# A change to a kernel

A Trainium2 kernel in raw Bass. Each change is traced through the code before it is run; then its result is given, and at the end why.

## The inputs

From the reference program:

~~~python
kernel_name = 'mk_gps_d1_gnn_r8_b77f11'
~~~

The reference program's inputs, by name, type and shape:

~~~text
x: float32 [1250, 768]
src: int32 [41250]
dst: int32 [41250]
L0_gnn_W1: float32 [768, 2048]
L0_gnn_att_src1: float32 [4, 512]
L0_gnn_att_dst1: float32 [4, 512]
L0_gnn_b1: float32 [2048]
L0_gnn_W2: float32 [2048, 768]
L0_gnn_att_src2: float32 [1, 768]
L0_gnn_att_dst2: float32 [1, 768]
L0_gnn_b2: float32 [768]
L0_mix_qkv_w: float32 [2304, 768]
L0_mix_qkv_b: float32 [2304]
L0_mix_proj_w: float32 [768, 768]
L0_mix_proj_b: float32 [768]
L0_mix_rf: float32 [256, 96]
L0_ffn_Wg: float32 [768, 4]
L0_ffn_bg: float32 [4]
L0_ffn_Wge: float32 [4, 768, 8]
L0_ffn_bge: float32 [4, 8]
L0_ffn_W1: float32 [32, 768, 384]
L0_ffn_b1: float32 [32, 384]
L0_ffn_W2: float32 [32, 384, 768]
L0_ffn_b2: float32 [32, 768]
~~~

## The kernel

This version passes the check below. Parts that the changes do not touch are left out, as marked.

~~~python
from contextlib import ExitStack
import concourse.bass as bass
from concourse import mybir
F32 = mybir.dt.float32
F16 = mybir.dt.float16
BF16 = mybir.dt.bfloat16
I32 = mybir.dt.int32
ALU = mybir.AluOpType
ACT = mybir.ActivationFunctionType
AX = mybir.AxisListType
N = 1250
NT = 10
P = N // NT
D = 768
KD = D // 128
H1 = 4
C1 = 512
F1 = H1 * C1
KF = F1 // 128
# ... lines 20 to 24 left out
RB = 3
EROWS = 324
EG = 3
EGP = EROWS // EG
WIN = 16
NW = 80
SPLIT = 8
SLO = 157
# ... lines 33 to 35 left out
MD = D // MH
RF = 256
NE = 32
NG = 4
EPG = NE // NG
# ... lines 41 to 43 left out
SLOT = 128
# ... lines 45 to 47 left out
XR = 3
# ... lines 49 to 54 left out
        self.eng, self.sem, self.base, self.i, self.per, self.j = eng, sem, 0, 0, 0, 0
# ... lines 56 to 66 left out
class FirstWeights:
    def __init__(self, cx, wide, rest):
        square = lambda a: a.rearrange("p (t d) -> p t d", d=P)
        self.rows = [wide[:, 0:2 * N].rearrange("p (r n) -> p r n", n=N)]
# ... lines 71 to 74 left out
        self.e_ready, self.exp_done, self.w_ready = (cx.sem("gat1_" + s) for s in ("e_ready", "exp_done", "w_ready"))
        self.rows_loaded = [cx.sem(f"gat1_rows_loaded{b}") for b in range(2)]
        self.c_loaded = [cx.sem(f"gat1_c_loaded{b}") for b in range(2)]
class Ctx:
    def __init__(self, nc):
        self.nc, self.sems = nc, []
# ... lines 81 to 86 stand in the diff
        with self.nc.Block(no_gpsimd_drain=True):
            pass
def rows_dma(eng, dst, src, sem):
    eng.dma_start(dst[0:PM], src[0:PM]).then_inc(sem, 16)
    eng.dma_start(dst[PM:P], src[PM:P]).then_inc(sem, 16)
def sb(nc, st, name, shape, dt=F32):
    return st.enter_context(nc.sbuf_tensor(name, shape, dt))
def pb(nc, st, name, shape, dt=F32):
    return st.enter_context(nc.psum_tensor(name, shape, dt))
def refine_rstd(step, dve, rstd, std, veps, tmp):
    step(dve.reciprocal(rstd, std))
    step(dve.tensor_tensor(tmp, rstd, rstd, ALU.mult))
# ... lines 99 to 105 stand in the diff
    stats_done, aggr_done, veps_done, sqrt_done, scale_ready, xn_ready, transposed, used_dve, used_act, id_done = (
# ... lines 107 to 127 stand in the diff
        mv = sb(nc, st, "mv", [P, NT, 2])
# ... lines 129 to 141 left out
        rng = sb(nc, st, "edge_rng", [EGP, 2, EG])
        row = sb(nc, st, "edge_row", [EGP, EG])
        row1 = sb(nc, st, "edge_row1", [EGP, 2, EG])
# ... lines 145 to 152 stand in the diff
        def load_edges(eng, t, v):
            for lo, hi_ in ((0, 96), (96, FULL)):
                eng.dma_start(t[lo:hi_, :, :].rearrange("p g e -> p (g e)"),
                              v[lo * PE_ROWS:hi_ * PE_ROWS].rearrange("(p e) -> p e", e=PE_ROWS)).then_inc(loaded, 16)
# ... lines 157 to 167 left out
        def _(pool):
# ... lines 169 to 179 left out
            pool.iota(off[:], [[WIN * SPLIT, NW]], base=0, channel_multiplier=0, **kw)
            pool.memset(czero[:], 0.0)
            pool.wait_ge(span_ready, 1)
            pool.partition_all_reduce(allb[:], best[:], EGP, bass.bass_isa.ReduceOp.max).then_inc(span_max, 1)
        @block.vector
        def _(dve):
            step = Chain(dve, dve_step)
            dve.wait_ge(loaded, 6 * 16)
# ... lines 188 to 248 left out
            dve.memset(sloT[:, EROWS:EROWS + 2 * RB], 0.0)
            for j, dest in enumerate((keyT, sloT)):
                dve.wait_ge(turned, j + 1)
# ... lines 252 to 269 stand in the diff
            act.wait_ge(blank, 2)
            load_edges(act, si, src)
# ... lines 272 to 315 left out
def numerator(nc, cx, tag, half, rfT, qT, kv, attn, load_next):
    HH, A, HT = MH // 2, MD + 1, NT // 2
    feat, exped, num, num_used = (cx.sem(tag + s) for s in ("feat", "exped", "num", "num_used"))
    dve_step = cx.sem(tag + "num_step")
    with ExitStack() as st:
# ... lines 321 to 362 left out
        def _(dve):
            step = Chain(dve, dve_step)
            dve.sem_inc(num_used, 2)
            with dve.Fori(0, HH // 2) as i:
                step.start(i, 8)
                for b in range(2):
                    for j in range(2):
# ... lines 370 to 373 left out
                        dve.tensor_tensor(attn[:, j * HT:(j + 1) * HT, bass.ds((i * 2 + b) * MD + half * HH * MD, MD)],
# ... lines 375 to 387 stand in the diff
        junk = sb(nc, st, "proj_junk", [128, 2, D])
# ... lines 389 to 394 left out
        def _(sp):
# ... lines 396 to 399 left out
            for t in range(NT):
                b = t % XR
                if t < KF // KC:
                    sp.dma_start(w2s[:, t * KC:(t + 1) * KC, :],
                                 W2[t * KC * 128:(t + 1) * KC * 128, :].rearrange("(k p) n -> p k n", p=128)
                                 ).then_inc(w2_loaded[t], 16)
                sp.wait_ge(summed, 2 * t + 2)
                rows_dma(sp, x1_dram[t * P:(t + 1) * P, :], xr[:, b, :], stores[b])
# ... lines 408 to 415 stand in the diff
                b = t % 2
# ... lines 417 to 448 left out
        def _(dve):
# ... lines 450 to 480 left out
            for t in range(NT):
# ... lines 482 to 489 stand in the diff
    for c in range(3):
        cols = slice(c * D + half * HW, c * D + (half + 1) * HW)
# ... lines 492 to 498 stand in the diff
    SCALE = MD ** -0.5
    RING = 8
# ... lines 501 to 512 stand in the diff
    KH = KD // 2
    slice_loaded = [cx.sem(tag + f"slice_loaded{k}") for k in range(KD // 2)]
    with ExitStack() as st:
        qT = sb(nc, st, tag + "qT", [A, HH, N])
        kv = sb(nc, st, tag + "kv", [128, HH, 2, A])
        with ExitStack() as st1:
# ... lines 519 to 524 left out
            vs = sb(nc, st1, tag + "vs", [P, HH, A])
            kT = sb(nc, st1, tag + "kT", [A, HH, P])
            phik = sb(nc, st1, tag + "phik", [P, HH, RF])
            zero = sb(nc, st1, tag + "zero", [P, 128])
# ... lines 529 to 537 left out
            def span(eng, win):
                second = eng.value_load(spans[0:1, win:win + 1], min_val=RB, max_val=EROWS - RB)
                end = eng.value_load(spans[0:1, NW + win:NW + win + 1], min_val=2 * RB, max_val=EROWS + RB - 1)
                return second, end
# ... lines 542 to 561 left out
            def _(dve):
                step = Chain(dve, dve_step)
                dve.wait_ge(b_loaded, 48 * (half + 1))
                if half == 0:
# ... lines 566 to 571 stand in the diff
                    def window(i):
                        win = half * PER * NT + i
                        second, end = span(dve, win)
                        def rows(r):
# ... lines 576 to 606 left out
                    for t in range(NT):
# ... lines 608 to 618 left out
                                              ).then_inc(ready, 1)
# ... lines 620 to 626 stand in the diff
                                          ).then_inc(v_evac, 1)
                        window(PER * t + 2)
                        window(PER * t + 3)
# ... lines 630 to 635 left out
            def _(act):
                def keep_counts(i):
                    act.wait_ge(counted, i + 1)
                    if i >= 2:
                        act.wait_ge(s_stored[i % 2], 16 * (i // 2))
                    act.activation(cout[i % 2][:], S[:], ACT.Copy).then_inc(s_evac, 1)
# ... lines 642 to 648 left out
                for t in range(NT):
# ... lines 650 to 652 left out
                    act.wait_ge(k_turned, t + 1)
                    if t >= 1:
                        act.wait_ge(phi, 2 * t)
# ... lines 656 to 666 stand in the diff
            @block.tensor
            def _(pe):
                pe.sem_inc(used, RING)
# ... lines 670 to 687 left out
                def features(t, j):
                    pe.wait_ge(kT_done, t + 1)
                    if t + j >= 1:
                        pe.wait_ge(exped, 2 * t + j)
                    for h in range(2):
                        last = pe.matmul(PH[:, h, :], kT[:, 2 * j + h, :], rfT[:], start=True, stop=True,
                                         skip_group_check=True)
                    last.then_inc(phi, 1)
                def keys_values(t, j, stop):
                    pe.wait_ge(exped, 2 * t + j + 1)
                    pe.wait_ge(v_evac, t + 1)
                    for h in range(2 * j, 2 * j + 2):
                        for m in range(2):
# ... lines 701 to 710 stand in the diff
                        def rows(fresh):
                            n = pe.snap(count)
                            s = pe.snap(n & (RING - 1), min_val=0, max_val=RING - 1)
                            pe.wait_ge(hot, n)
                            for b in range(RB):
                                last = pe.matmul(S[:], CA[:, bass.ds(s * RB + b, 1), :].rearrange("p o k -> p (o k)"),
                                                 CB[:, bass.ds(s * RB + b, 1), :].rearrange("p o k -> p (o k)"),
                                                 start=fresh and b == 0, stop=False, skip_group_check=True)
                            last.then_inc(used, 1)
                            pe.reg_add(count, count, 1)
                        if i >= 1:
                            pe.wait_ge(s_evac, i)
                        rows(True)
                        with pe.Fori(second, end, RB) as _:
                            rows(False)
                        pe.matmul(S[:, 0:16], czero[:], islo[:, 0:16], start=False, stop=True, skip_group_check=True
                                  ).then_inc(counted, 1)
# ... lines 728 to 733 stand in the diff
                        if more:
                            gemm(0, t + 1, q_done, q_evac)
                        at = half * PER * NT + PER * t
# ... lines 737 to 740 left out
                        window(PER * t + 1, *span(pe, at + 1))
# ... lines 742 to 755 stand in the diff
    MASK0, MAX_PER, MAX_PAIR, MT_PAIR = 1, 3, 16, 17
    J = 2 * H1
# ... lines 758 to 765 left out
    rows_loaded, looped, masked, maxed, turned, copied, m_ready, m_turned, m_copied, m_stored, consts = (
        cx.sem("mask_" + s) for s in ("rows_loaded", "looped", "masked", "maxed", "turned", "copied", "m_ready",
                                      "m_turned", "m_copied", "m_stored", "consts"))
    w_loaded = [cx.sem(f"first_w_loaded{b}") for b in range(2)]
# ... lines 770 to 773 left out
    with ExitStack() as st:
        wide, rest = space
# ... lines 776 to 785 left out
        rows = h[H1 - 1][:].rearrange("p t c -> p (t c)")[:, 0:H1 * N].rearrange("p (h n) -> p h n", n=N)
# ... lines 787 to 794 left out
        B = lambda hd, i, j: w[hd % 2][:, i * HK:(i + 1) * HK, j * HC:(j + 1) * HC]
# ... lines 796 to 799 left out
        def _(sp):
# ... lines 801 to 809 left out
            load_w(1)
# ... lines 811 to 816 stand in the diff
                sp.wait_ge(turned, 3 * (t - 1))
# ... lines 818 to 853 left out
        def _(dve):
# ... lines 855 to 860 left out
            def weight_sum(hd, i):
                W = WT[hd % 2]
# ... lines 863 to 876 left out
            def largest(i):
                t, hd = i // H1, i % H1
                if hd == 0:
                    if 1 <= t < NT - 1:
                        loop(t + 1)
                    dve.wait_ge(masked, t + 1)
                if i == 0:
                    dve.wait_ge(rows_loaded, 64)
                else:
                    dve.wait_ge(maxed, i)
                dve.tensor_tensor_reduce(out=junk[:], in0=rows[0:P, hd, :], in1=mk[t % 2], scale=1.0,
                                         scalar=-3.0e38, op0=ALU.subtract, op1=ALU.max,
                                         accum_out=big[:, t, hd:hd + 1]).then_inc(maxed, 1)
# ... lines 890 to 908 left out
            dve.tensor_tensor(S3, xnT[:, 0:HK, 0:TOK], S3, ALU.subtract).then_inc(s_ready, 1)
            dve.wait_ge(s_ready, 2)
# ... lines 911 to 919 stand in the diff
                                  ALU.subtract).then_inc(gat.e_ready, 1)
            def weights(t):
                dve.wait_ge(gat.exp_done, t + 1)
                dve.wait_ge(gat.c_loaded[t], 32)
                dve.tensor_tensor(gat.wt[t], gat.e[t], gat.cnt[t], ALU.mult).then_inc(gat.w_ready, 1)
            for n in range(PAIRS):
                hd, i = n // HT, n % HT
                tile_of(n, c11, p2_done, 0, 0, Y2)
# ... lines 928 to 936 stand in the diff
                if n == PAIRS - 2:
                    for b in range(2):
# ... lines 939 to 952 stand in the diff
                    dve.wait_ge(maxed, H1 * NT)
# ... lines 954 to 962 left out
        def _(act):
# ... lines 964 to 973 left out
            def keep_counts(t):
                b = t % 2
                if t >= 2:
                    act.wait_ge(c_stores[b], 16 * (t // 2))
                for j in range(3):
                    act.wait_ge(turned, 3 * t + j + 1)
                    last = act.activation(co[b][:, 4 * j:4 * j + width[j], :], tiles(T[j], j, slice(0, P)), ACT.Copy)
                last.then_inc(copied, 1)
# ... lines 982 to 988 left out
            for n in range(PAIRS):
# ... lines 990 to 997 left out
                for t in range(NT):
# ... lines 999 to 1007 stand in the diff
                for k in range(HK):
# ... lines 1009 to 1076 left out
            for n in range(PAIRS):
# ... lines 1078 to 1089 left out
                if n == MAX_PAIR:
                    pe.wait_ge(copied, NT)
                    pe.wait_ge(m_ready, 1)
                    for j in range(3):
                        for t in range(width[j]):
# ... lines 1095 to 1107 stand in the diff
        brow = sb(nc, st, "gat1_brow", [128, F1])
        rows = [gat.rows[0], sb(nc, st, "gat1_rows1", [128, 2, N])[:]]
# ... lines 1110 to 1142 left out
        def _(pool):
            pool.memset(w2[:, :, D + 2:D + 4], 0.0).then_inc(ext_ready, 1)
            pool.tensor_copy(w2[:, :, D // 2:D // 2 + 2], wa2[:]).then_inc(ext_ready, 1)
        @block.vector
# ... lines 1147 to 1152 stand in the diff
                if t == 0:
                    dve.wait_ge(rows_loaded[hb], (hd - hb) * 16 + 32)
                dve.wait_ge(e_ready, g)
                step(dve.tensor_tensor(u, al[:, :, bass.ds(hd, 1)].to_broadcast([P, NT, P]),
                                       rows[hb][0:P, 0:1, t * P:(t + 1) * P].to_broadcast([P, NT, P]), ALU.add))
                step(dve.scalar_tensor_tensor(u, u, SLOPE, u, ALU.mult, ALU.max))
                dve.wait_ge(w_ready, g - 1)
                dve.tensor_tensor(e[b], u, rows[hb][0:P, 1:2, t * P:(t + 1) * P].to_broadcast([P, NT, P]),
                                  ALU.subtract).then_inc(e_ready, 1)
            def weights(hd, t):
                b, g = t % 2, hd * NT + t
                dve.wait_ge(exp_done, g + 1)
                dve.wait_ge(c_loaded[b], hd * (2 * HT16) + 32 * (t // 2 + 1))
                dve.wait_ge(agg, g + 1)
                dve.tensor_tensor(wt[b], e[b], cnt[b], ALU.mult).then_inc(w_ready, 1)
# ... lines 1168 to 1184 left out
            def body(hd, hb, first, last):
                for t in range(NT):
                    if t + 2 < NT:
# ... lines 1188 to 1193 stand in the diff
                    elif not last:
                        weights(hd + 1, t + 2 - NT)
# ... lines 1196 to 1198 left out
        def _(act):
            act.sem_inc(t_evac, 2)
# ... lines 1201 to 1206 stand in the diff
                        exp_scores(hd, t + 2)
# ... lines 1208 to 1213 left out
                    if not (first and t < 2):
                        act.wait_ge(stored[b], hd * HT16 + 16 * (t // 2))
                    act.activation(oT[b][:], T[b][:], ACT.Copy).then_inc(t_evac, 1)
                    act.wait_ge(t_evac, hd * NT + (t + 3))
# ... lines 1218 to 1225 stand in the diff
            pe.sem_inc(turned, 2)
# ... lines 1227 to 1252 left out
def load_second_weights(eng, c, W2, w, w_loaded):
    KC, HW = 4, D // 2
    for j in range(2):
        eng.dma_start(w[:, c * KC:(c + 1) * KC, j * (HW + 2):j * (HW + 2) + HW],
                      W2[c * KC * 128:(c + 1) * KC * 128, j * HW:(j + 1) * HW].rearrange("(k p) n -> p k n", p=128)
# ... lines 1258 to 1264 stand in the diff
    in_loaded = [first_loaded, cx.sem("gat2p_in1")]
# ... lines 1266 to 1273 left out
    turned, copied, stored = (cx.sem("gat2p_" + s) for s in ("turned", "copied", "stored"))
# ... lines 1275 to 1278 left out
    with ExitStack() as st:
# ... lines 1280 to 1285 left out
        S = flat[:, 2 * KH * W:2 * KH * W + PART]
# ... lines 1287 to 1294 left out
        B = lambda i, j: w[:, i * KH:(i + 1) * KH, j * W:(j + 1) * W]
        A = lambda n, i, j: pair[n % 2][:, i, j * PART:(j + 1) * PART]
# ... lines 1297 to 1300 left out
        @block.sync
# ... lines 1302 to 1307 stand in the diff
            def load_sums(n):
# ... lines 1309 to 1342 left out
        def _(dve):
# ... lines 1344 to 1364 left out
            def largest(t):
                if t >= 1:
                    dve.wait_ge(maxed, t)
                dve.tensor_tensor_reduce(out=junk[:], in0=row[0:P, :], in1=mask[:, t, :], scale=1.0, scalar=-3.0e38,
                                         op0=ALU.subtract, op1=ALU.max, accum_out=big[:, t:t + 1]).then_inc(maxed, 1)
# ... lines 1370 to 1388 left out
            def c12_of(n):
                tile_of(n, c12, p3_done, 0, 1, X[n % 2], C(n, 0, 1), 0)
            c22_of(0)
            for j in range(3):
                dve.wait_ge(turned, j + 1)
# ... lines 1394 to 1404 stand in the diff
                largest(t)
            c12_of(1)
# ... lines 1407 to 1529 left out
        self.eng, self.sem, self.n = eng, sem, 0
# ... lines 1531 to 1536 left out
def gat2_route_phase(nc, cx, al2, rows_m, u, e0, wt0, cnt0, e_ready, exp_done, w_ready, c_loaded, c_dram, h2, x1, x_loaded, rows_t, rows_loaded, wg, wge, bg, bge, xn2_dram,
                     out, ident, b2s, b2_loaded, b2_dram, comb, cT, codes, posm, etab, offs, total, ntile, tstart,
                     load_experts, out_stored, spare):
    BATCHES = ((0, 4), (4, 7), (7, 10))
# ... lines 1541 to 1547 left out
    (stats_done, sqrt_done, scale_ready, xn_ready, turned, t_evac, w_loaded, lg_done, lg_added, zeroed, zstored) = (
        cx.sem("rn_" + s) for s in
        ("stats_done", "sqrt_done", "scale_ready", "xn_ready", "turned", "t_evac", "w_loaded", "lg_done", "lg_added",
         "zeroed", "zstored"))
    xn_stored = [cx.sem(f"rn_stored{b}") for b in range(2)]
    (consts, exp_in, exp_out, cum_ready, counted, comb_ready, y_done, y_added, pre, cmp_zero) = (
        cx.sem("rt_" + s) for s in
        ("consts", "exp_in", "exp_out", "cum_ready", "counted", "comb_ready", "y_done", "y_added", "pre", "cmp_zero"))
# ... lines 1556 to 1571 left out
        zero = sb(nc, st, "rn_zero", [SLOT, 384])
# ... lines 1573 to 1589 left out
        rest = sb(nc, st, "rt_rest", [P, TG, EPG])
# ... lines 1591 to 1675 left out
            def step(ins):
                steps.after(steps.put(ins))
            def scores(t):
                b = t % 2
                dve.wait_ge(e_ready, t)
                step(dve.tensor_tensor(u, al2[:, :, 0:1].to_broadcast([P, NT, P]),
                                       rows_t[0:P, t * P:(t + 1) * P].unsqueeze(1).to_broadcast([P, NT, P]), ALU.add))
                step(dve.scalar_tensor_tensor(u, u, SLOPE, u, ALU.mult, ALU.max))
                if t >= 2:
                    dve.wait_ge(w_ready, t - 1)
                dve.tensor_tensor(e[b], u, rows_m[0:P, t * P:(t + 1) * P].unsqueeze(1).to_broadcast([P, NT, P]),
                                  ALU.subtract).then_inc(e_ready, 1)
            def weights(t):
                b = t % 2
                dve.wait_ge(exp_done, t + 1)
                dve.wait_ge(c_loaded[b], 32 * (t // 2 + 1))
                if t >= 2:
                    dve.wait_ge(agg, t - 1)
                dve.tensor_tensor(wt[b], e[b], cnt[b], ALU.mult).then_inc(w_ready, 1)
# ... lines 1695 to 1714 left out
            def logits(t):
                if t == 0:
                    dve.wait_ge(w_loaded, 64)
                dve.wait_ge(lg_done, t + 1)
                dve.tensor_tensor(gl[:, t, :], LG[:, 0:NG], brow[0:P, 0:NG], ALU.add)
                dve.tensor_tensor(el[:, t * NG:(t + 1) * NG, :].rearrange("p g e -> p (g e)"), LG[:, NG:L],
                                  brow[0:P, NG:L], ALU.add).then_inc(lg_added, 1)
# ... lines 1722 to 1868 left out
            def exp_scores(t):
                act.wait_ge(e_ready, t + 1)
                act.activation(e[t % 2], e[t % 2], ACT.Exp).then_inc(exp_done, 1)
# ... lines 1872 to 1942 left out
            def logits(t):
                pe.wait_ge(t_evac, use_of(t) + 1)
                if t == 0:
                    pe.wait_ge(w_loaded, 64)
                if t >= 1:
                    pe.wait_ge(lg_added, t)
                given[0] += 1
                for k in range(KD):
                    last = pe.matmul(LG, xT[t % 2][:, k, :], w[:, k, :], start=(k == 0),
                                     stop=(k == KD - 1))
                last.then_inc(lg_done, 1)
# ... lines 1954 to 2023 left out
    w1, w2 = weights
# ... lines 2025 to 2038 left out
    w1, w2 = weights
# ... lines 2040 to 2281 left out
def build(nc, ins, out):
    x = ins["x"]
    dram = lambda name, *shape: nc.dram_tensor(name, shape, F32).ap()
    with ExitStack() as st:
        cx = Ctx(nc)
        x1_dram = dram("x1_dram", N, D)
        alT_dram = dram("alT_dram", 2 * H1, N)
        mT_dram = dram("mT_dram", H1, N)
        al2T_dram = dram("al2T_dram", 2, N)
        m2T_dram = dram("m2T_dram", 1, N)
        ct_dram = dram("ct_dram", NW * 128, SLO)
# ... lines 2293 to 2296 left out
        ident = sb(nc, st, "ident", [128, 128])
        wa2 = sb(nc, st, "gnn_wa2", [128, KF, 2])
        wa = sb(nc, st, "gnn_wa", [128, KD, 2 * H1])
        with ExitStack() as st1:
            st_x = ExitStack()
            xnT = st_x.enter_context(nc.sbuf_tensor("xnT", [128, KD, N], F32, side="right"))
            with ExitStack() as st2:
# ... lines 2304 to 2309 stand in the diff
                rfT = sb(nc, st2, "mix_rfT", [MD + 1, RF])
                xr = sb(nc, st2, "proj_x", [P, XR, D])
                xr_loaded = [cx.sem(f"proj_x_loaded{b}") for b in range(XR)]
                counting = (sb(nc, st2, "count_ikey", [128, 128]), sb(nc, st2, "count_islo", [128, SLO], F16),
# ... lines 2314 to 2318 left out
                def load_half(half):
                    return lambda eng: load_mix_weights(eng, half, ins["L0_mix_qkv_w"], ins["L0_mix_qkv_b"], w_qkv,
                                                        b_qkv, mix_loaded, mix_b_loaded)
                def load_proj(eng):
                    eng.dma_start(w_proj, ins["L0_mix_proj_w"].rearrange("(k p) n -> p k n", p=128)
                                  ).then_inc(proj_loaded, 16)
# ... lines 2325 to 2338 stand in the diff
            wide, rest = sb(nc, st1, "first_wide", [128, 5 * N]), sb(nc, st1, "first_rest", [128, KD * C1 * 7 // 4])
# ... lines 2340 to 2354 stand in the diff
        codes = sb(nc, st, "codes", [P, NT, NE, 6], BF16)
# ... lines 2356 to 2377 left out
        with ExitStack() as st1:
# ... lines 2379 to 2385 left out
            m_loaded, e_ready, exp_done, w_ready = (
                cx.sem("gat2_" + s) for s in ("m_loaded", "e_ready", "exp_done", "w_ready"))
            c_loaded = [cx.sem(f"gat2_c_loaded{b}") for b in range(2)]
# ... lines 2389 to 2395 stand in the diff
                             load_experts, out_stored, h0[:, 0:2 * KF * P])
# ... lines 2397 to 2407 left out
    ins = {k: nc.dram_tensor(f"in_{k}", a.shape, mybir.dt.from_np(a.dtype), kind="ExternalInput").ap()
           for k, a in arrays.items()}
# ... lines 2410 to 2413 left out
~~~

## The check

Each version is built for the chip and then run in the instruction-level simulator with its race detector on. The run must end, and the outputs must be finite and agree with the reference within bounds. A version can fail by a data race, a semaphore race, a deadlock, NaN or inf, wrong values, a read of memory that it has not written, or a refusal by the build. The simulator fills memory that was never written with NaN and refuses most reads of bytes that still belong to an earlier tile.

## Change 1, to the kernel above

~~~diff
--- before.py
+++ after.py
@@ -81,6 +81,9 @@
     def sem(self, name):
         self.sems.append(self.nc.alloc_semaphore(name=name))
         return self.sems[-1]
+    def release(self, sems):
+        self.nc.clear_and_free_semaphores(sems)
+        self.sems = [s for s in self.sems if s not in sems]
     def clear(self):
         self.nc.clear_and_free_semaphores(self.sems)
         self.sems = []
@@ -99,7 +102,23 @@
     step(dve.tensor_tensor(tmp, tmp, veps, ALU.mult))
     step(dve.tensor_scalar(tmp, tmp, -0.5, 1.5, ALU.mult, ALU.add))
     step(dve.tensor_tensor(rstd, rstd, tmp, ALU.mult))
-def norm_phase(nc, cx, x, ident, xnT, src, dst, keyT, sloT, spans, counting, rf_dram, rfT, rf_loaded, load_next):
+DIV_SHIFT = 10
+DIV = (1 << DIV_SHIFT) // RB + 1
+def window_steps(step, dve, allb, spi, spans):
+    assert all(n * DIV >> DIV_SHIFT == n // RB for n in range(EROWS + RB))
+    step(dve.tensor_scalar(allb[:, 0, :], allb[:, 0, :], -1.0, 1000.0, ALU.mult, ALU.add))
+    step(dve.tensor_scalar(allb[:, 0, :], allb[:, 0, :], float(EROWS - 2 * RB), None, ALU.min))
+    step(dve.tensor_tensor(allb[:, 1, :], allb[:, 1, :], allb[:, 0, :], ALU.subtract))
+    step(dve.tensor_scalar(allb[:, 1, :], allb[:, 1, :], 0.0, float(RB - 1), ALU.max, ALU.add))
+    step(dve.tensor_scalar(spi[:, 0, :], allb[:, 1, :], float(DIV), None, ALU.mult))
+    step(dve.tensor_scalar(spi[:, 1, :], spi[:, 0, :], DIV_SHIFT, None, ALU.logical_shift_right))
+    step(dve.tensor_copy(allb[:, 1, :], spi[:, 1, :]))
+    step(dve.tensor_scalar(allb[:, 1, :], allb[:, 1, :], 2.0, float(RB), ALU.max, ALU.mult))
+    step(dve.tensor_tensor(allb[:, 1, :], allb[:, 1, :], allb[:, 0, :], ALU.add))
+    step(dve.tensor_scalar(allb[:, 0, :], allb[:, 0, :], float(RB), None, ALU.add))
+    step(dve.tensor_copy(spans[:], allb[0:1, :, :].rearrange("p e w -> p (e w)")))
+def norm_phase(nc, cx, x, ident, xnT, src, dst, keyT, sloT, spans, counting, rf_dram, rfT, rf_loaded, allb,
+               span_max, load_next):
     GROUPS = ((0, 3), (3, 7), (7, 10))
     RING = 3
     x_loaded = [cx.sem(f"norm_x_loaded{t}") for t in range(NT)]
@@ -107,21 +126,18 @@
         cx.sem(f"norm_{s}") for s in
         ("stats_done", "aggr_done", "veps_done", "sqrt_done", "scale_ready", "xn_ready", "transposed", "used_dve",
          "used_act", "id_done"))
-    blank, loaded, iotas, key_ready, turned, span_ready, span_max, copied = (
+    blank, loaded, iotas, key_ready, turned, span_ready, copied = (
         cx.sem("edge_" + s) for s in
-        ("blank", "loaded", "iotas", "key_ready", "turned", "span_ready", "span_max", "copied"))
+        ("blank", "loaded", "iotas", "key_ready", "turned", "span_ready", "copied"))
     dve_step = cx.sem("norm_dve_step")
     ikey, islo, off, czero = counting
     PE_ROWS = EG * ER
     FULL = EDGES // PE_ROWS
     REST = EDGES - FULL * PE_ROWS
-    DIV_SHIFT = 10
-    DIV = (1 << DIV_SHIFT) // RB + 1
     PART_SHIFT = 17
     PART = (1 << PART_SHIFT) // SLO + 1
     assert all(n * PART >> PART_SHIFT == n // SLO for n in range(N)) and N * PART < 1 << 24
     assert FULL < EGP and EGP * EG == EROWS
-    assert all(n * DIV >> DIV_SHIFT == n // RB for n in range(EROWS + RB))
     with ExitStack() as st:
         xa = sb(nc, st, "xa", [P, NT, D])
         stats = sb(nc, st, "stats", [P, NT, 2, 6])
@@ -145,8 +161,6 @@
         win = sb(nc, st, "edge_win", [EGP, NW])
         c1 = sb(nc, st, "edge_c1", [EGP, NW])
         best = sb(nc, st, "edge_best", [EGP, 2, NW])
-        allb = sb(nc, st, "edge_allb", [EGP, 2, NW])
-        spi = sb(nc, st, "edge_spi", [EGP, 2, NW], I32)
         tp = [[pb(nc, st, f"tp{b}{h}", [128, 3, P]) for h in range(2)] for b in range(2)]
         T = [pb(nc, st, f"edge_T{j}", [128, EROWS]) for j in range(2)]
         block = st.enter_context(nc.Block(no_gpsimd_drain=True))
@@ -252,18 +266,6 @@
                 dve.tensor_copy(dest[:, 0:EROWS].rearrange("k (p g) -> k g p", g=EG),
                                 T[j][:].rearrange("k (g p) -> k g p", g=EG)).then_inc(copied, 1)
             copy(8)
-            dve.wait_ge(span_max, 1)
-            step(dve.tensor_scalar(allb[:, 0, :], allb[:, 0, :], -1.0, 1000.0, ALU.mult, ALU.add))
-            step(dve.tensor_scalar(allb[:, 0, :], allb[:, 0, :], float(EROWS - 2 * RB), None, ALU.min))
-            step(dve.tensor_tensor(allb[:, 1, :], allb[:, 1, :], allb[:, 0, :], ALU.subtract))
-            step(dve.tensor_scalar(allb[:, 1, :], allb[:, 1, :], 0.0, float(RB - 1), ALU.max, ALU.add))
-            step(dve.tensor_scalar(spi[:, 0, :], allb[:, 1, :], float(DIV), None, ALU.mult))
-            step(dve.tensor_scalar(spi[:, 1, :], spi[:, 0, :], DIV_SHIFT, None, ALU.logical_shift_right))
-            step(dve.tensor_copy(allb[:, 1, :], spi[:, 1, :]))
-            step(dve.tensor_scalar(allb[:, 1, :], allb[:, 1, :], 2.0, float(RB), ALU.max, ALU.mult))
-            step(dve.tensor_tensor(allb[:, 1, :], allb[:, 1, :], allb[:, 0, :], ALU.add))
-            step(dve.tensor_scalar(allb[:, 0, :], allb[:, 0, :], float(RB), None, ALU.add))
-            step(dve.tensor_copy(spans[:], allb[0:1, :, :].rearrange("p e w -> p (e w)")))
             copy(9)
         @block.scalar
         def _(act):
@@ -375,13 +377,13 @@
                                           R[j][:, :, 0:MD], den[:, j, :].unsqueeze(2).to_broadcast([P, HT, MD]),
                                           ALU.mult).then_inc(num_used, 1)
             step.end(HH // 2)
-def proj_phase(nc, cx, attn, w, w_loaded, proj_b, gnn_b2, x, xr, x_loaded, x1_dram, ident, W2, a_src2, a_dst2, wa2):
+def proj_phase(nc, cx, attn, w, w_loaded, proj_b, gnn_b2, x, xr, x_loaded, x1_dram, ident, W2, a_src2, a_dst2, wa2, stores, done_with):
     (loaded, turned, copied_a, copied_d, projected, summed, biased) = (
         cx.sem("proj_" + s) for s in ("loaded", "turned", "copied_a", "copied_d", "projected", "summed", "biased"))
     a2_loaded, wa2_step = cx.sem("proj_a2_loaded"), cx.sem("proj_wa2_step")
-    stores = [cx.sem(f"proj_stores{b}") for b in range(XR)]
     KC = 4
     w2_loaded = [cx.sem(f"proj_w2_loaded{c}") for c in range(KF // KC)]
+    cx.release(done_with)
     with ExitStack() as st:
         w2s = sb(nc, st, "proj_w2s", [128, KF, D])
         a2 = sb(nc, st, "proj_a2", [128, 2, D])
@@ -408,8 +410,6 @@
                 if t + XR < NT:
                     sp.wait_ge(stores[b], 32 * (t // XR + 1))
                     rows_dma(sp, xr[:, b, :], x[(t + XR) * P:(t + XR + 1) * P, :], x_loaded[b])
-            for b in range(XR):
-                sp.wait_ge(stores[b], 32 * len(range(b, NT, XR)))
         @block.tensor
         def _(pe):
             def turn(t):
@@ -482,8 +482,8 @@
                 add(t)
                 if t + 2 < NT:
                     turn(t + 2)
-                if t >= 2:
-                    for k in range(2 * (t - 2), 2 * (t - 1)):
+                if 1 <= t <= KF // 2:
+                    for k in range(2 * (t - 1), 2 * t):
                         attention_columns(k)
 def load_mix_weights(sp, half, wqkvT, qkv_b, w, brow, w_loaded, b_loaded):
     HW = D // 2
@@ -492,7 +492,7 @@
         sp.dma_start(w[:, :, c, :], wqkvT[:, cols].rearrange("(k p) n -> p k n", p=128)).then_inc(w_loaded[c], 16)
         sp.dma_start(brow[:, c, :], qkv_b[cols].partition_broadcast(128)).then_inc(b_loaded, 16)
 def mix_half_phase(nc, cx, half, rfT, rf_loaded, xnT, ident, w, brow, w_loaded, b_loaded, attn, gnn_w1, a_src, a_dst,
-                   wa, keyT, sloT, spans, counting, ct_dram, load_next):
+                   wa, keyT, sloT, span_tiles, counting, ct_dram, load_next):
     HH = MH // 2
     HW = HH * MD
     A = MD + 1
@@ -501,12 +501,14 @@
     PER = NW // (2 * NT)
     tag = f"mix{half}_"
     (q_done, k_done, v_done, q_evac, k_evac, v_evac, qsq, ksq, q_ready, k_ready, q_turned, k_turned, qT_done, kT_done,
-     phi, exped, kv_step, kv_copied, consts) = (
+     phi, exped, kv_step, kv_copied, consts, kv_opened) = (
         cx.sem(tag + s) for s in
         ("q_done", "k_done", "v_done", "q_evac", "k_evac", "v_evac", "qsq", "ksq", "q_ready", "k_ready", "q_turned",
-         "k_turned", "qT_done", "kT_done", "k_phi", "k_exped", "kv_step", "kv_copied", "consts"))
+         "k_turned", "qT_done", "kT_done", "k_phi", "k_exped", "kv_step", "kv_copied", "consts", "kv_opened"))
     hot, used, counted, s_evac = (cx.sem(tag + "count_" + s) for s in ("hot", "used", "counted", "s_evac"))
     ikey, islo, off, czero = counting
+    spans, allb, spi, span_max = span_tiles
+    steps_ready = cx.sem(tag + "count_steps_ready")
     s_stored = [cx.sem(tag + f"count_stored{b}") for b in range(2)]
     dve_step = cx.sem(tag + "dve_step")
     a_loaded, wa_step = cx.sem(tag + "a_loaded"), cx.sem(tag + "wa_step")
@@ -566,6 +568,10 @@
                     dve.wait_ge(rf_loaded, 16)
                     step(dve.memset(rfT[MD:A, :], 1.0))
                 step(dve.tensor_scalar(brow[:, 0:2, :], brow[:, 0:2, :], SCALE, None, ALU.mult))
+                if half == 0:
+                    dve.wait_ge(span_max, 1)
+                    window_steps(step, dve, allb, spi, spans)
+                dve.sem_inc(steps_ready, 1)
                 dve.wait_ge(consts, 2)
                 with dve.register(tag + "count_turn_dve") as turn:
                     dve.reg_mov(turn, 1)
@@ -620,7 +626,9 @@
                         window(PER * t)
                         window(PER * t + 1)
                         dve.wait_ge(v_done, t + 1)
-                        if t >= 1:
+                        if t == 0:
+                            dve.wait_ge(kv_opened, 2)
+                        else:
                             dve.wait_ge(kv_step, 2 * t)
                         dve.tensor_tensor(vs[:, :, 0:MD], G[2][:].rearrange("p (h d) -> p h d", d=MD),
                                           brow[0:P, 2, :].rearrange("p (h d) -> p h d", d=MD), ALU.add
@@ -656,11 +664,14 @@
                     act.activation(kT[:], TQ[:], ACT.Copy).then_inc(kT_done, 1)
                     keep_counts(PER * t + 1)
                     for j in range(2):
+                        if (t, j) == (NT - 1, 1):
+                            keep_counts(PER * t + 2)
                         act.wait_ge(phi, 2 * t + j + 1)
                         if t >= 1:
                             act.wait_ge(kv_step, 2 * (t - 1) + j + 1)
                         act.activation(phik[:, 2 * j:2 * j + 2, :], PH[:], ACT.Exp).then_inc(exped, 1)
-                    keep_counts(PER * t + 2)
+                    if t + 1 < NT:
+                        keep_counts(PER * t + 2)
                     if t + 1 < NT:
                         squares(t + 1)
                     keep_counts(PER * t + 3)
@@ -701,10 +712,6 @@
                             last = pe.matmul(KV[j][:, h % 2, m, :], phik[:, h, m * 128:(m + 1) * 128],
                                              vs[:, h, :], start=False, stop=stop, skip_group_check=True)
                     last.then_inc(kv_step, 1)
-                pe.wait_ge(consts, 2)
-                for j in range(2):
-                    pe.matmul(KV[j][:].rearrange("p h m a -> p (h m a)"), zero[:],
-                              vs[:].rearrange("p h a -> p (h a)"), start=True, stop=False, skip_group_check=True)
                 with pe.register(tag + "count_turn_pe") as count:
                     pe.reg_mov(count, 1)
                     def window(i, second, end):
@@ -728,6 +735,12 @@
                     gemm(0, 0, q_done, q_evac)
                     gemm(1, 0, k_done, k_evac)
                     gemm(2, 0, v_done, v_evac)
+                    pe.wait_ge(consts, 2)
+                    for j in range(2):
+                        pe.matmul(KV[j][:].rearrange("p h m a -> p (h m a)"), zero[:],
+                                  vs[:].rearrange("p h a -> p (h a)"), start=True, stop=False, skip_group_check=True
+                                  ).then_inc(kv_opened, 1)
+                    pe.wait_ge(steps_ready, 1)
                     for t in range(NT):
                         more = t + 1 < NT
                         turn(0, t)
@@ -742,14 +755,20 @@
                         features(t, 0)
                         if more:
                             gemm(2, t + 1, v_done, v_evac)
-                        features(t, 1)
-                        window(PER * t + 2, *span(pe, at + 2))
+                        if more:
+                            features(t, 1)
+                            window(PER * t + 2, *span(pe, at + 2))
+                        else:
+                            window(PER * t + 2, *span(pe, at + 2))
+                            features(t, 1)
+                            window(PER * t + 3, *span(pe, at + 3))
                         keys_values(t, 0, not more)
                         keys_values(t, 1, not more)
-                        window(PER * t + 3, *span(pe, at + 3))
+                        if more:
+                            window(PER * t + 3, *span(pe, at + 3))
         numerator(nc, cx, tag, half, rfT, qT, kv, attn, load_next)
 def first_layer_phase(nc, cx, W1, xnT, wa, ident, al, alT_dram, ct_dram, c_dram, mask_dram, mT_dram, h,
-                      space, gat):
+                      space, gat, x1_stored):
     HC, HK, HT = C1 // 2, KD // 2, NT // 2
     PAIRS = H1 * HT
     TOK = HT * P
@@ -811,6 +830,8 @@
             sp.wait_ge(rows_copied, CH)
             sp.dma_start(alT_dram, alT).then_inc(al_stored, 16)
             sp.wait_ge(al_stored, 16)
+            for b in range(XR):
+                sp.wait_ge(x1_stored[b], 32 * len(range(b, NT, XR)))
             for hd in range(H1):
                 sp.dma_start(rows[:, hd, :], alT_dram[hd, :].partition_broadcast(128)).then_inc(rows_loaded, 16)
             for t in range(2, NT):
@@ -911,9 +932,10 @@
             dve.tensor_tensor(S4[:], xnT[:, HK:KD, 0:TOK], S2[:], ALU.subtract).then_inc(s_ready, 1)
             dve.wait_ge(al_turned, 1)
             dve.tensor_copy(al[:], T[0][0:P, 0:NT * J].rearrange("p (t j) -> p t j", j=J)).then_inc(al_kept, 1)
-            def logits(t):
+            def raw_logits(t):
                 step(dve.tensor_tensor(gat.u, al[:, :, 0:1].to_broadcast([P, NT, P]),
                                        gat.rows[0][0:P, 0:1, t * P:(t + 1) * P].to_broadcast([P, NT, P]), ALU.add))
+            def slopes():
                 step(dve.scalar_tensor_tensor(gat.u, gat.u, SLOPE, gat.u, ALU.mult, ALU.max))
             def scores(t):
                 dve.tensor_tensor(gat.e[t], gat.u, gat.rows[0][0:P, 1:2, t * P:(t + 1) * P].to_broadcast([P, NT, P]),
@@ -928,9 +950,10 @@
                 some_largest(n, 0)
                 if n == PAIRS - 1:
                     dve.wait_ge(gat.e_ready, 1)
-                    logits(1)
-                    scores(1)
+                    raw_logits(1)
                 tile_of(n, c22, p5_done, 1, 1, Y5)
+                if n == PAIRS - 1:
+                    slopes()
                 dve.wait_ge(c22, n + 1)
                 tile_of(n, c21, p4_done, 1, 0, Y4)
                 some_largest(n, 1)
@@ -939,14 +962,13 @@
                         dve.wait_ge(mask_stores[b], 16 * (NT // 2))
                     dve.wait_ge(al_kept, 1)
                     dve.wait_ge(gat.rows_loaded[0], 32)
-                    logits(0)
+                    raw_logits(0)
+                    slopes()
                 if n == PAIRS - 1:
                     weights(0)
                 tile_of(n, c12, p3_done, 0, 1, Y5)
                 if n == PAIRS - 2:
                     scores(0)
-                if n == PAIRS - 1:
-                    weights(1)
                 if i >= 1 and hd + 1 < H1:
                     weight_sum(hd + 1, i - 1)
                 if n == MAX_PAIR - 1:
@@ -999,9 +1021,8 @@
                     if turn_pair(t) == n:
                         keep_counts(t)
                 if n == PAIRS - 1:
-                    for t in range(2):
-                        act.wait_ge(gat.e_ready, t + 1)
-                        act.activation(gat.e[t], gat.e[t], ACT.Exp).then_inc(gat.exp_done, 1)
+                    act.wait_ge(gat.e_ready, 1)
+                    act.activation(gat.e[0], gat.e[0], ACT.Exp).then_inc(gat.exp_done, 1)
         @block.tensor
         def _(pe):
             def product(bank, stationary, moving, fresh, done):
@@ -1095,13 +1116,12 @@
                             last = pe.transpose(T[j][0:H1, t * P:(t + 1) * P], m[:, 4 * j + t, :], ident[0:P, 0:P])
                         last.then_inc(m_turned, 1)
 def gat1_phase(nc, cx, b1, h, al, alT_dram, mT_dram, c_dram, h1T_dram, ident, W2, wa2, w2, w2_loaded, ext_ready,
-               first_pair, first_loaded, gat):
+               first_pair, first_loaded, gat, stored):
     agg, mn_ready, exp_mn, elu_ready, turned, t_evac, dve_step, b_loaded = (
         cx.sem("gat1_" + s) for s in
         ("agg", "mn_ready", "exp_mn", "elu_ready", "turned", "t_evac", "dve_step", "b_loaded"))
     e_ready, exp_done, w_ready, rows_loaded, c_loaded = gat.e_ready, gat.exp_done, gat.w_ready, gat.rows_loaded, gat.c_loaded
     u, e, wt, cnt = gat.u, gat.e, gat.wt, gat.cnt
-    stored = [cx.sem(f"gat1_stored{b}") for b in range(2)]
     HC = C1 // 2
     HT16 = 16 * NT // 2
     with ExitStack() as st:
@@ -1147,6 +1167,8 @@
         def _(dve):
             step = Chain(dve, dve_step)
             dve.sem_inc(mn_ready, 2)
+            dve.tensor_tensor(e[1], u, rows[0][0:P, 1:2, P:2 * P].to_broadcast([P, NT, P]), ALU.subtract
+                              ).then_inc(e_ready, 1)
             dve.wait_ge(b_loaded, 16)
             def scores(hd, t, hb):
                 b, g = t % 2, hd * NT + t
@@ -1188,6 +1210,8 @@
                         scores(hd, t + 2, hb)
                     elif not last:
                         scores(hd + 1, t + 2 - NT, 1 - hb)
+                    if first and t == 0:
+                        weights(0, 1)
                     normalise(hd, t)
                     if t + 2 < NT:
                         weights(hd, t + 2)
@@ -1201,6 +1225,7 @@
             def exp_scores(hd, t):
                 act.wait_ge(e_ready, hd * NT + (t + 1))
                 act.activation(e[t % 2], e[t % 2], ACT.Exp).then_inc(exp_done, 1)
+            exp_scores(0, 1)
             def body(hd, hb, first, last):
                 for t in range(NT):
                     if t + 2 < NT:
@@ -1218,8 +1243,6 @@
                     act.dma_start(h1T_dram[t, :, :].rearrange("p (f d) -> p f d", d=P)[:, bass.ds(hd * 4, 4), :],
                                   oT[b][:]).then_inc(stored[b], 16)
             heads(body)
-            for b in range(2):
-                act.wait_ge(stored[b], H1 * HT16)
         @block.tensor
         def _(pe):
             pe.sem_inc(agg, 2)
@@ -1258,7 +1281,7 @@
                       ).then_inc(w_loaded, 16)
 def gat2_project_phase(nc, cx, w, w_loaded, ext_ready, h1T_dram, s_dram, mask_dram, ident, h2, al2T_dram, m2T_dram,
                        x1_dram, x1_all, x1, x_loaded, rows_t, rows_loaded, first_pair, first_loaded, scratch, c_dram,
-                       rows_m, u, e0, wt0, cnt0, m_loaded, e_ready, exp_done, w_ready, c_loaded):
+                       rows_m, u, e0, wt0, cnt0, m_loaded, e_ready, exp_done, w_ready, c_loaded, h1_stored):
     KH, HT, HW = KF // 2, NT // 2, D // 2
     W = HW + 2
     PART = KH * P
@@ -1302,6 +1325,7 @@
         def _(sp):
             def load_pair(n):
                 for i in range(2):
+                    sp.wait_ge(h1_stored[i], 16 * ((H1 - 1) * HT + n + 1))
                     sp.dma_start(pair[n % 2][:, i, :], h1T_dram[2 * n + i, :, :]).then_inc(in_loaded[n % 2], 16)
             def load_mask(t):
                 rows_dma(sp, mask[:, t, :], mask_dram[t, :, :], mask_loaded)
@@ -1394,11 +1418,10 @@
                 dve.tensor_copy(alT[:, 4 * j * P:(4 * j + width[j]) * P],
                                 T[j][:, 0:width[j], :].rearrange("p t d -> p (t d)")).then_inc(copied, 1)
             c22_of(1)
+            c12_of(0)
             dve.wait_ge(row_loaded, 16)
             dve.wait_ge(mask_loaded, 32 * NT)
-            largest(0)
-            c12_of(0)
-            for t in (1, 2):
+            for t in (0, 1, 2):
                 largest(t)
             c22_of(2)
             for t in (3, 4, 5):
@@ -2304,6 +2327,9 @@
                 keyT = sb(nc, st2, "keyT", [128, EROWS + 2 * RB])
                 sloT = sb(nc, st2, "sloT", [128, EROWS + 2 * RB])
                 spans = sb(nc, st2, "spans", [1, 2 * NW], I32)
+                allb = sb(nc, st2, "edge_allb", [EGP, 2, NW])
+                spi = sb(nc, st2, "edge_spi", [EGP, 2, NW], I32)
+                span_max = cx.sem("edge_span_max")
                 attn = sb(nc, st2, "attn", [P, NT, D])
                 w_qkv = sb(nc, st2, "mix_w", [128, KD, 3, D // 2])
                 b_qkv = sb(nc, st2, "mix_brow", [128, 3, D // 2])
@@ -2325,14 +2351,16 @@
                     for t in range(XR):
                         rows_dma(eng, xr[:, t, :], x[t * P:(t + 1) * P, :], xr_loaded[t])
                 norm_phase(nc, cx, x, ident, xnT, ins["src"], ins["dst"], keyT, sloT, spans, counting,
-                           ins["L0_mix_rf"], rfT, rf_loaded, load_half(0))
+                           ins["L0_mix_rf"], rfT, rf_loaded, allb, span_max, load_half(0))
                 for half in range(2):
                     mix_half_phase(nc, cx, half, rfT, rf_loaded, xnT, ident, w_qkv, b_qkv, mix_loaded, mix_b_loaded,
                                    attn, ins["L0_gnn_W1"], ins["L0_gnn_att_src1"], ins["L0_gnn_att_dst1"], wa, keyT,
-                                   sloT, spans, counting, ct_dram, load_half(1) if half == 0 else load_proj)
+                                   sloT, (spans, allb, spi, span_max), counting, ct_dram, load_half(1) if half == 0 else load_proj)
+                done_with = [s for s in cx.sems if s not in xr_loaded + [proj_loaded]]
+                x1_stored = [cx.sem(f"proj_stores{b}") for b in range(XR)]
                 proj_phase(nc, cx, attn, w_proj, proj_loaded, ins["L0_mix_proj_b"], ins["L0_gnn_b2"], x, xr,
-                           xr_loaded, x1_dram, ident, ins["L0_gnn_W2"], ins["L0_gnn_att_src2"], ins["L0_gnn_att_dst2"], wa2)
-            cx.clear()
+                           xr_loaded, x1_dram, ident, ins["L0_gnn_W2"], ins["L0_gnn_att_src2"], ins["L0_gnn_att_dst2"], wa2,
+                           x1_stored, done_with)
             al = sb(nc, st, "al", [P, NT, 2 * H1])
             h = [sb(nc, st if hd == 0 else st1, f"h_head{hd}", [128, NT, C1 + 1]) for hd in range(H1)]
             h0 = h[0][:].rearrange("p t c -> p (t c)")
@@ -2340,15 +2368,16 @@
             gat = FirstWeights(Ctx(nc), wide[:], rest[:])
             first_pair = h0[:, 0:2 * KF * P].rearrange("p (i n) -> p i n", i=2)
             first_layer_phase(nc, cx, ins["L0_gnn_W1"], xnT, wa, ident, al, alT_dram, ct_dram, c_dram, mask_dram,
-                              mT_dram, h, (wide[:], rest[:]), gat)
+                              mT_dram, h, (wide[:], rest[:]), gat, x1_stored)
             cx.clear()
             st_x.close()
             shared = st.enter_context(nc.sbuf_tensor("w2_and_experts", [128, KF * (D + 4)], F32, side="right"))
             w2 = shared[:].rearrange("p (k n) -> p k n", n=D + 4)
             w2_loaded, ext_ready, first_loaded = (
                 cx.sem("gat2p_" + s) for s in ("w_loaded", "ext_ready", "first_loaded"))
+            h1_stored = [cx.sem(f"gat1_stored{b}") for b in range(2)]
             gat1_phase(nc, cx, ins["L0_gnn_b1"], h, al, alT_dram, mT_dram, c_dram, h1T_dram, ident, ins["L0_gnn_W2"],
-                       wa2, w2, w2_loaded, ext_ready, first_pair, first_loaded, gat)
+                       wa2, w2, w2_loaded, ext_ready, first_pair, first_loaded, gat, h1_stored)
         x1_all = sb(nc, st, "x1", [128, NT, D])
         x1 = x1_all[0:P]
         x1_loaded = cx.sem("x1_loaded")
@@ -2389,7 +2418,7 @@
             gat2_project_phase(nc, cx, w2, w2_loaded, ext_ready, h1T_dram, s_dram, mask_dram, ident, h2, al2T_dram,
                                m2T_dram, x1_dram, x1_all, x1, x1_loaded, rows_t, rows_loaded, first_pair, first_loaded,
                                scratch, c_dram, rows_m, u, e0, wt0, cnt0, m_loaded, e_ready, exp_done, w_ready,
-                               c_loaded[0])
+                               c_loaded[0], h1_stored)
             gat2_route_phase(nc, cx, al2, rows_m, u, e0, wt0, cnt0, e_ready, exp_done, w_ready, c_loaded, c_dram, h2, x1, x1_loaded, rows_t, rows_loaded, ins["L0_ffn_Wg"],
                              ins["L0_ffn_Wge"], ins["L0_ffn_bg"], ins["L0_ffn_bge"], xn2_dram, out, ident, b2s,
                              b2_loaded, ins["L0_ffn_b2"], comb, cT, codes, posm, etab, offs, total, ntile, tstart,
~~~

### Trace

1. The diff, in order.
- `Ctx.release`: clears and frees a subset of `cx.sems`.
- `window_steps` now holds the span arithmetic. `allb` and `spi` become longer-lived tiles, and `span_max` becomes a caller's semaphore.
- `norm_phase`: its `wait_ge(span_max, 1)` and the steps are gone.
- `proj_phase`: gains `cx.release(done_with)`, loses the final store waits, and runs `attention_columns` one trip earlier.
- `mix_half_phase`: new `kv_opened` and `steps_ready`. The KV opening matmuls move after the first gemms, and the last trip is reordered on PE and ACT.
- First layer: waits `x1_stored`. The second score tile is split, its tail moving to `gat1_phase`.
- `gat1_phase`: the final `stored` waits go. `load_pair` in gat2 waits `h1_stored`.
- gat2 projection: `c12_of(0)` runs before `largest(0)`.
- `build`: the `cx.clear()` after proj is removed, and the new arguments are passed.

2. Release. `done_with` is built before `x1_stored` and before the semaphores of `proj_phase`, and leaves out `xr_loaded` and `proj_loaded`, the prefetches still live. All semaphores printed in `proj_phase` are allocated before `cx.release`, so none takes a freed number. The freed ones are next taken by the first layer, past the proj block. Does anything still wait on a freed one? `span_max` is waited in mix half 0, and `mix_b_loaded` in each half by `48 * (half + 1)`. The store waits for `s_stored` at the end of mix are left out. No printed use follows the clear.

3. Earlier attention columns. `1 <= t <= KF // 2` with KF = 16 gives t = 1..8 and k = 0..15, the same set as t = 2..9 before. At t = 1, k = 0, 1 need chunk 0. At t = 7, k = 12, 13 need chunk 3, issued at sp trip 3 after `summed` reached 6, which DVE gives at t = 2. No cycle.

4. Is `sem_inc(steps_ready, 1)` a completion signal? The Trainium skill's PSUM page warns that a sequencer increment can fire while an earlier engine instruction is in flight. The last engine instruction before it is `step(dve.tensor_copy(spans[:], ...))` in half 0. The Chain body is left out, but `scores` in gat1 has `step(scalar_tensor_tensor(u...))` and then a plain, unstepped read of `u`. That is safe only if `step` waits after its instruction. So `spans` has landed before the increment, and PE loads its spans after `wait_ge(steps_ready, 1)`. In half 1 the spans are old and the increment is only a token.

5. Who orders `allb` and its source? Pool writes `allb` from `best` and increments `span_max`; DVE waits for it before `window_steps`. `allb` is now in `st2`, so the write itself is covered. `best` remains in the norm stack, and its memory is reused by mix tiles. Nothing inside norm now waits for the reduction. The order rests on the end of the Block, opened with `no_gpsimd_drain=True`, whose exact effect is not printed. Pool still has to reach the block's end, yet a sequencer-only arrival would not prove completion. The mix offsets over `best` are left out too. This remains a risk and is not a shown race.

6. KV opening. PE runs three gemms, then waits `consts`, then opens both KV banks, incrementing `kv_opened` to 2. Those matmuls read all of `vs`. DVE at t = 0 could now overwrite `vs` since `v_done` comes earlier; `dve.wait_ge(kv_opened, 2)` closes that. The first `keys_values` follows on PE in order, so `start=True` still comes first. DVE reaches `steps_ready` before it needs anything from the loop, so PE's wait ends.

7. Last mix trip, t = 9, PER = 4. PE: features(9,0) gives phi 19; window 38; features(9,1); window 39; then keys_values. ACT: keep_counts(37), exp j = 0 (needs kv_step 17, exists after t = 8) gives exped 19, keep_counts(38) waits counted 39, then phi 20, exp, keep_counts(39). Window 38 needs s_evac 38, given by keep_counts(37). features(9,1) needs exped 19, present. Window 39 needs s_evac 39, from keep_counts(38), which waits for window 38 and for SP's earlier store from `cout[0]`. DVE's v_evac for t = 9 needs kv_step 18, done in t = 8. It closes. The middle trip t = 4 keeps its old order.

8. x1 stores left in flight. The source `xr` is freed with `st2`. Offsets from the start of `st2`, rounding up to 32 B: keyT 1344, sloT 1344, spans 640, allb 640, spi 640, attn 30720, mix_w 27648, mix_brow 4608, rfT 1024, so `xr` spans about 68608 to 77824. Afterwards `al` takes 320 and each head 20544, so `h[3]` starts near 61952 and ends near 82500: `xr` lies wholly within it. `rows` aliases `h[H1 - 1]`, and its load sits after `sp.wait_ge(x1_stored[b], 32 * len(...))`, values 128, 96, 96. Each slot's earlier store is waited before the slot is reloaded, so the totals are exact.

9. Second score tile. The first layer's last pair: `raw_logits(1)` after e_ready 1, then `slopes()`, leaving `u` finished. gat1's DVE writes e[1], e_ready 2; ACT's added `exp_scores(0, 1)` waits 2 and makes exp_done 2. In body t = 0, `scores(0,2)` waits e_ready 2 and w_ready 1 (from `weights(0)`), then `weights(0,1)` waits exp_done 2, c_loaded[1] 32, and agg 2, which `pe.sem_inc(agg, 2)` supplies. w_ready becomes 2 before `weights(0,2)`; `scores(0,3)` then waits 2. No cycle. Whether the counts reload in gat1 waits w_ready for its first use of slot 1 is left out.

10. h1 stores. Each head stores five tiles per slot. `load_pair(n)` waits `16 * (15 + n + 1)`: n = 0 gives 256, n = 4 gives 320, the full total. ACT waits each slot's previous store before rewriting `oT[b]`, so the threshold means that tile of head 3 has landed and all earlier ones with it. No `cx.clear()` is printed between the phases. The last `oT` reads may still run as gat2 tiles take over that memory: the offset of `oT` and the gat2 writers' waits are left out. The stores are issued near the end of gat1, so this is the second open risk.

11. gat2 reorder: `largest(0)` after `c12_of(0)` keeps the `maxed` chain 0, 1, 2, and moves two load waits later. No printed wait by PE depends on it. `allb` and `spi` add only 1280 B to mix.

12. Weighing. All printed counts, the last trip, and the handoff of `u`, `e`, `vs` and `xr` close. The riskiest accesses are the reduction's read of `best` past the norm block and the last `oT` stores past gat1; no printed line shows a conflicting write for either. For `xr`, the same kind of hazard, the closing line is `sp.wait_ge(x1_stored[b], ...)` just before `rows` is loaded. The forecast is a pass, with a data race as the main alternative.

Verdict before the run: it passes the check (chance of passing: 66 in 100).

### Result

The version failed with a data race.

~~~text
RaceCondition: Single-core race (core 0)
WRITE(mix0_a) without proper synchronization with prior op READ(edge_best) which is Pool instruction #17, but this WRITE is only synchronized with Pool instructions through #11. The current op is SDMA packets on HWDGE queue of SP (qSPDynamicHW) engines 0,1,2,3,4,5,6,7,8,9,10,11,12,13,14,15 (#20 on engine 0).
Prior Instruction I-89 :  PL PartitionAllReduce wait:S[edge_span_ready]>=1 out=[dt.float32@edge_allb_set:[[160, 108], [1, 160]]] in=[dt.float32@edge_best_set:[[160, 108], [1, 160]]] isa_opcode=240 verify=True op_name=PartitionAllReduce _channels=108 _reduce_op=ReduceOp.max  update:S[edge_span_max]++1
Current Instruction I-438 :  SP DMACopy out=[dt.float32@mix0_a_set:[[4096, 128], [1, 2048]]] in=[dt.float32@in_L0_gnn_att_src1_set:[[0, 128], [1, 2048]]] queue=qSPDynamicHW mode=Copy oob_is_err=True cce_op=AluOpType.bypass single_packet=False ant_dge_precooked=True  update:S[mix0_a_loaded]+=16
~~~

## Trying a fix

Step 5 found this fault. The prior op is its reduction, Pool #17, reading `edge_best`; the current op is SP's load into `mix0_a`, ordered only after Pool #11. Moving `best` into `st2` beside `allb` protects it from every mix writer and keeps the deferred wait.

~~~diff
--- before.py
+++ after.py
@@ -118,5 +118,5 @@
     step(dve.tensor_scalar(allb[:, 0, :], allb[:, 0, :], float(RB), None, ALU.add))
     step(dve.tensor_copy(spans[:], allb[0:1, :, :].rearrange("p e w -> p (e w)")))
-def norm_phase(nc, cx, x, ident, xnT, src, dst, keyT, sloT, spans, counting, rf_dram, rfT, rf_loaded, allb,
+def norm_phase(nc, cx, x, ident, xnT, src, dst, keyT, sloT, spans, counting, rf_dram, rfT, rf_loaded, best, allb,
                span_max, load_next):
     GROUPS = ((0, 3), (3, 7), (7, 10))
@@ -161,5 +161,4 @@
         win = sb(nc, st, "edge_win", [EGP, NW])
         c1 = sb(nc, st, "edge_c1", [EGP, NW])
-        best = sb(nc, st, "edge_best", [EGP, 2, NW])
         tp = [[pb(nc, st, f"tp{b}{h}", [128, 3, P]) for h in range(2)] for b in range(2)]
         T = [pb(nc, st, f"edge_T{j}", [128, EROWS]) for j in range(2)]
@@ -2328,4 +2327,5 @@
                 sloT = sb(nc, st2, "sloT", [128, EROWS + 2 * RB])
                 spans = sb(nc, st2, "spans", [1, 2 * NW], I32)
+                best = sb(nc, st2, "edge_best", [EGP, 2, NW])
                 allb = sb(nc, st2, "edge_allb", [EGP, 2, NW])
                 spi = sb(nc, st2, "edge_spi", [EGP, 2, NW], I32)
@@ -2352,5 +2352,5 @@
                         rows_dma(eng, xr[:, t, :], x[t * P:(t + 1) * P, :], xr_loaded[t])
                 norm_phase(nc, cx, x, ident, xnT, ins["src"], ins["dst"], keyT, sloT, spans, counting,
-                           ins["L0_mix_rf"], rfT, rf_loaded, allb, span_max, load_half(0))
+                           ins["L0_mix_rf"], rfT, rf_loaded, best, allb, span_max, load_half(0))
                 for half in range(2):
                     mix_half_phase(nc, cx, half, rfT, rf_loaded, xnT, ident, w_qkv, b_qkv, mix_loaded, mix_b_loaded,
~~~

Mix tiles can no longer reuse the bytes of `best`, and DVE's `wait_ge(span_max, 1)` still guards `allb`. Norm's total stays the same; mix and proj grow by 640 B, whose room is not shown. `xr` moves to about 69248 to 78464, still inside `h[3]`. The first race may have hidden one on the last `oT` stores past gat1, which is the main remaining risk, so a pass is only moderately likely. Chance of passing: 66 in 100.

The patched version passed the check.

The run confirms the cure and that 640 B more fits in mix and proj; the patched version was not run on a chip. `best` now lives in `st2` until after mix half 0's DVE passes `wait_ge(span_max, 1)`, so no wait is added and the deferred arithmetic stays. The patch gives up those bytes. Restoring norm's DVE wait would also order the bytes, but would take back part of the change.

## Why change 1 failed

The deciding rule is on the Trainium skill's GPSIMD page: a Pool instruction's completion gates whatever waits on its semaphore, and it does not hold back the next Pool instruction. Before the change, norm's DVE program held `dve.wait_ge(span_max, 1)` and could not reach the block's end until the reduction was complete. That protected its input as well as its output.

A chip has the same missing order. If the DMA lands early, the reduction can read attention vectors and `spans` can be wrong. How often that happens was not run.

The trace in hindsight. Step 5 reached the right place and let it go: it closed with "This remains a risk and is not a shown race". Step 12 excused it because "no printed line shows a conflicting write".

The assumption left unchecked was that the block's end, or separate addresses, might protect `best`. The printed `no_gpsimd_drain=True` gives no ground to count on a Pool drain, and only DVE received the moved wait. The exact new owner needs left-out lines; the lost ordering does not.

The patch leaves the code behind the second risk, `oT` in step 10, as it was, and the check then passed, so that risk did not show as a fault; some of the lines that order those bytes are left out. The sums of step 8 and the counts of step 7 hold on recount; with the patch `xr` starts 640 B later and still lies within `h[3]`.

To carry over. When a change moves the only wait on a Pool instruction out of a block that skips the Pool drain, check every operand of that instruction, inputs included, for memory freed at the block's end. Extending the output's lifetime does not protect the input.
